# Reordering tile-1 transposes and pair products ahead of the previous chunk's MLP in a raw-semaphore DLRM tower

A Trainium2 kernel in raw Bass, reviewed for correctness before it was run.

## The reference

~~~python
import numpy as np
import jax
import jax.numpy as jnp
def _softmax(x, axis=-1):
    return jax.nn.softmax(x, axis=axis)
def _gelu(x):
    return jax.nn.gelu(x, approximate=True)
def _silu(x):
    return jax.nn.silu(x)
def _sigmoid(x):
    return jax.nn.sigmoid(x)
def _layernorm(x, axis=-1, eps=1e-05):
    m = jnp.mean(x, axis=axis, keepdims=True)
    v = jnp.var(x, axis=axis, keepdims=True)
    return (x - m) / jnp.sqrt(v + eps)
def _scatter_add(tgt, idx, src, axis=0):
    return tgt.at[idx].add(src)
def _segment_sum(src, seg, n):
    return jax.ops.segment_sum(src, seg, n)
kernel_name = 'mk_dlrm_tower_d1_rec_r8_6eff44'
def setup_inputs(seed: int=0):
    np.random.seed(seed)
    _w = jnp.asarray
    def _rec_inputs():
        import jax
        import jax.numpy as jnp
        _tk = jax.random.key(seed)
        ids = jnp.stack([jax.random.randint(jax.random.fold_in(_tk, 200 + f), (2048,), 0, v, jnp.int32) for f, v in enumerate([1000, 1000, 12500, 1000, 1000, 1250, 1000, 125000, 12500, 1000, 1000, 12500, 12500, 1000, 1250, 1000, 1000, 12500, 1250, 1000, 1250, 1000, 1250, 1000, 1000, 1250])], axis=1)
        tbl_0 = 0.05 * jax.random.normal(jax.random.fold_in(_tk, 500 + 0), (1000, 128), jnp.float32)
        tbl_1 = 0.05 * jax.random.normal(jax.random.fold_in(_tk, 500 + 1), (1000, 128), jnp.float32)
        tbl_2 = 0.05 * jax.random.normal(jax.random.fold_in(_tk, 500 + 2), (12500, 128), jnp.float32)
        tbl_3 = 0.05 * jax.random.normal(jax.random.fold_in(_tk, 500 + 3), (1000, 128), jnp.float32)
        tbl_4 = 0.05 * jax.random.normal(jax.random.fold_in(_tk, 500 + 4), (1000, 128), jnp.float32)
        tbl_5 = 0.05 * jax.random.normal(jax.random.fold_in(_tk, 500 + 5), (1250, 128), jnp.float32)
        tbl_6 = 0.05 * jax.random.normal(jax.random.fold_in(_tk, 500 + 6), (1000, 128), jnp.float32)
        tbl_7 = 0.05 * jax.random.normal(jax.random.fold_in(_tk, 500 + 7), (125000, 128), jnp.float32)
        tbl_8 = 0.05 * jax.random.normal(jax.random.fold_in(_tk, 500 + 8), (12500, 128), jnp.float32)
        tbl_9 = 0.05 * jax.random.normal(jax.random.fold_in(_tk, 500 + 9), (1000, 128), jnp.float32)
        tbl_10 = 0.05 * jax.random.normal(jax.random.fold_in(_tk, 500 + 10), (1000, 128), jnp.float32)
        tbl_11 = 0.05 * jax.random.normal(jax.random.fold_in(_tk, 500 + 11), (12500, 128), jnp.float32)
        tbl_12 = 0.05 * jax.random.normal(jax.random.fold_in(_tk, 500 + 12), (12500, 128), jnp.float32)
        tbl_13 = 0.05 * jax.random.normal(jax.random.fold_in(_tk, 500 + 13), (1000, 128), jnp.float32)
        tbl_14 = 0.05 * jax.random.normal(jax.random.fold_in(_tk, 500 + 14), (1250, 128), jnp.float32)
        tbl_15 = 0.05 * jax.random.normal(jax.random.fold_in(_tk, 500 + 15), (1000, 128), jnp.float32)
        tbl_16 = 0.05 * jax.random.normal(jax.random.fold_in(_tk, 500 + 16), (1000, 128), jnp.float32)
        tbl_17 = 0.05 * jax.random.normal(jax.random.fold_in(_tk, 500 + 17), (12500, 128), jnp.float32)
        tbl_18 = 0.05 * jax.random.normal(jax.random.fold_in(_tk, 500 + 18), (1250, 128), jnp.float32)
        tbl_19 = 0.05 * jax.random.normal(jax.random.fold_in(_tk, 500 + 19), (1000, 128), jnp.float32)
        tbl_20 = 0.05 * jax.random.normal(jax.random.fold_in(_tk, 500 + 20), (1250, 128), jnp.float32)
        tbl_21 = 0.05 * jax.random.normal(jax.random.fold_in(_tk, 500 + 21), (1000, 128), jnp.float32)
        tbl_22 = 0.05 * jax.random.normal(jax.random.fold_in(_tk, 500 + 22), (1250, 128), jnp.float32)
        tbl_23 = 0.05 * jax.random.normal(jax.random.fold_in(_tk, 500 + 23), (1000, 128), jnp.float32)
        tbl_24 = 0.05 * jax.random.normal(jax.random.fold_in(_tk, 500 + 24), (1000, 128), jnp.float32)
        tbl_25 = 0.05 * jax.random.normal(jax.random.fold_in(_tk, 500 + 25), (1250, 128), jnp.float32)
        _rk = jax.random.fold_in(_tk, 7)
        r_dense_output = -0.000520686 + 1.00062 * jax.random.normal(jax.random.fold_in(_rk, 101), (2048, 128), jnp.float32)
        W_top1 = 0.0405887 * jax.random.normal(jax.random.fold_in(_tk, 801), (607, 512), jnp.float32)
        W_top2 = 0.0441942 * jax.random.normal(jax.random.fold_in(_tk, 802), (512, 256), jnp.float32)
        W_top3 = 0.0625 * jax.random.normal(jax.random.fold_in(_tk, 803), (256, 1), jnp.float32)
        b_top1 = jnp.zeros((512,), jnp.float32)
        b_top2 = jnp.zeros((256,), jnp.float32)
        return (r_dense_output, ids, tbl_0, tbl_1, tbl_2, tbl_3, tbl_4, tbl_5, tbl_6, tbl_7, tbl_8, tbl_9, tbl_10, tbl_11, tbl_12, tbl_13, tbl_14, tbl_15, tbl_16, tbl_17, tbl_18, tbl_19, tbl_20, tbl_21, tbl_22, tbl_23, tbl_24, tbl_25, W_top1, b_top1, W_top2, b_top2, W_top3)
    r_dense_output, ids, tbl_0, tbl_1, tbl_2, tbl_3, tbl_4, tbl_5, tbl_6, tbl_7, tbl_8, tbl_9, tbl_10, tbl_11, tbl_12, tbl_13, tbl_14, tbl_15, tbl_16, tbl_17, tbl_18, tbl_19, tbl_20, tbl_21, tbl_22, tbl_23, tbl_24, tbl_25, W_top1, b_top1, W_top2, b_top2, W_top3 = _rec_inputs()
    def _L0_rec_setup():
        import jax, jax.numpy as jnp
        import numpy as np
        B, NUM_SPARSE, D = (2048, 26, 128)
        key = jax.random.key(seed)
        k1, k2 = jax.random.split(key)
        dense_output = jax.random.normal(k1, (B, D), dtype=jnp.float32)
        embeddings = jax.random.normal(k2, (B, NUM_SPARSE, D), dtype=jnp.float32)
        return {'dense_output': dense_output, 'embeddings': embeddings}
    _L0_rec_all = _L0_rec_setup()
    _L0_rec_in = {k: v for k, v in _L0_rec_all.items() if k in ()}
    del _L0_rec_all
    return {'r_dense_output': r_dense_output, 'ids': ids, 'tbl_0': tbl_0, 'tbl_1': tbl_1, 'tbl_2': tbl_2, 'tbl_3': tbl_3, 'tbl_4': tbl_4, 'tbl_5': tbl_5, 'tbl_6': tbl_6, 'tbl_7': tbl_7, 'tbl_8': tbl_8, 'tbl_9': tbl_9, 'tbl_10': tbl_10, 'tbl_11': tbl_11, 'tbl_12': tbl_12, 'tbl_13': tbl_13, 'tbl_14': tbl_14, 'tbl_15': tbl_15, 'tbl_16': tbl_16, 'tbl_17': tbl_17, 'tbl_18': tbl_18, 'tbl_19': tbl_19, 'tbl_20': tbl_20, 'tbl_21': tbl_21, 'tbl_22': tbl_22, 'tbl_23': tbl_23, 'tbl_24': tbl_24, 'tbl_25': tbl_25, 'W_top1': W_top1, 'b_top1': b_top1, 'W_top2': W_top2, 'b_top2': b_top2, 'W_top3': W_top3}
def reference(r_dense_output, ids, tbl_0, tbl_1, tbl_2, tbl_3, tbl_4, tbl_5, tbl_6, tbl_7, tbl_8, tbl_9, tbl_10, tbl_11, tbl_12, tbl_13, tbl_14, tbl_15, tbl_16, tbl_17, tbl_18, tbl_19, tbl_20, tbl_21, tbl_22, tbl_23, tbl_24, tbl_25, W_top1, b_top1, W_top2, b_top2, W_top3):
    import jax
    import jax.numpy as jnp
    def _L0_rec_ref(dense_output, embeddings):
        import jax, jax.numpy as jnp
        import numpy as np
        B, NUM_SPARSE, D = (2048, 26, 128)
        combined = jnp.concatenate([dense_output[:, None, :], embeddings], axis=1)
        interactions = jnp.einsum('bfd,bgd->bfg', combined, combined)
        F = combined.shape[1]
        iu, ju = jnp.triu_indices(F, k=1)
        interactions_flat = interactions[:, iu, ju]
        return jnp.concatenate([dense_output, interactions_flat], axis=1)
    e = jnp.stack([tbl_0[ids[:, 0]], tbl_1[ids[:, 1]], tbl_2[ids[:, 2]], tbl_3[ids[:, 3]], tbl_4[ids[:, 4]], tbl_5[ids[:, 5]], tbl_6[ids[:, 6]], tbl_7[ids[:, 7]], tbl_8[ids[:, 8]], tbl_9[ids[:, 9]], tbl_10[ids[:, 10]], tbl_11[ids[:, 11]], tbl_12[ids[:, 12]], tbl_13[ids[:, 13]], tbl_14[ids[:, 14]], tbl_15[ids[:, 15]], tbl_16[ids[:, 16]], tbl_17[ids[:, 17]], tbl_18[ids[:, 18]], tbl_19[ids[:, 19]], tbl_20[ids[:, 20]], tbl_21[ids[:, 21]], tbl_22[ids[:, 22]], tbl_23[ids[:, 23]], tbl_24[ids[:, 24]], tbl_25[ids[:, 25]]], axis=1)
    z = _L0_rec_ref(r_dense_output, e)
    z = z.reshape(z.shape[0], -1)
    h = jnp.concatenate([z, r_dense_output], axis=1)
    h = jnp.maximum(h @ W_top1 + b_top1, 0.0)
    h = jnp.maximum(h @ W_top2 + b_top2, 0.0)
    y = h @ W_top3
    return y
_drawn_inputs = setup_inputs
def setup_inputs(seed=0):
    import zlib
    import numpy as np
    out = dict(_drawn_inputs(seed))
    spreads = {'b_top1': (0.0, 0.1), 'b_top2': (0.0, 0.1)}
    factors = {}
    for name, (base, spread) in spreads.items():
        noise = np.random.default_rng([zlib.crc32(name.encode()), seed]).standard_normal(out[name].shape)
        drawn = base * np.exp(spread * noise) if base else spread * noise
        out[name] = jnp.asarray(drawn.astype(out[name].dtype))
    for name, factor in factors.items():
        out[name] = (out[name] * factor).astype(out[name].dtype)
    return out
~~~

## The kernel before

This version passed the check below.

~~~python
import concourse.bass as bass
from concourse import mybir
from contextlib import ExitStack
P = 128
QUAD = 32
B, D = 2048, 128
SPARSE = 26
F = SPARSE + 1
PAIRS = F * (F - 1) // 2
G = F - 1
N1, N2 = 512, 256
TILES = 2
CHUNK = TILES * P
CHUNKS = B // CHUNK
BANK = 512
LOOKUPS = [1, 2, 4, 5, 7, 10, 20]
VOCAB, VK = 1000, 8
VP = VOCAB // VK
U = len(LOOKUPS)
PARTS = 2
ONEHOTS = 3
SG = BANK // CHUNK
SGROUPS = [list(range(u, min(U, u + SG))) for u in range(0, U, SG)]
NS = len(SGROUPS)
TGROUPS = [[0, 3, 6, 9], [8, 11, 14, 17], [12, 15, 18, 21], [13, 16, 19, 22], [23, 24, 25, 26]]
NT = len(TGROUPS)
XSLOTS = [s for slots in TGROUPS for s in slots]
assert sorted(XSLOTS + LOOKUPS) == list(range(F)) and XSLOTS[0] == 0
FEATURES = [("lookup", 0), ("lookup", 1)]
for n in range(max(NT, U - 2)):
    FEATURES += [(0, n)] * (n < NT) + [("lookup", n + 2)] * (n + 2 < U)
FILL_ORDER = FEATURES + [(1, t) for t in range(NT)]
FILLS = len(FILL_ORDER)
SQ = P // QUAD
MB = 4
BANKS = 2
PG_SAMPLES = BANKS * MB * SQ
PGROUPS = P // PG_SAMPLES
DVE_QUADRANTS, ACT_QUADRANTS = (0, 1, 2), (3,)
MIXED = [("transpose", 0), ("transpose", 1)]
for n in range(max(NT - 2, PGROUPS)):
    MIXED += [("products", n)] * (n < PGROUPS) + [("transpose", n + 2)] * (n + 2 < NT)
KP = -(-PAIRS // P)
NB1, NB2 = N1 // P, N2 // P
def k_rows(i):
    return min(P, PAIRS - i * P)
def packs():
    row = 0
    for p in range(F - 1):
        g = p + 1
        while g < F:
            n = min(F - g, P - row % P)
            yield p, g, n, row
            g, row = g + n, row + n
PACKS = list(packs())
def step_slice(slots):
    step = slots[1] - slots[0] if len(slots) > 1 else 1
    return slice(slots[0], slots[-1] + 1, step)
def uses_before(c, i, n, buffers):
    if i >= buffers:
        return c * n + i - buffers + 1
    return (c - 1) * n + n - (n - 1 - i) % buffers
def dlrm_tower(nc, dense, ids, tables, w_top1, b_top1, w_top2, b_top2, w_top3, out):
    fp32 = mybir.dt.float32
    fp32r = mybir.dt.float32r
    fp16 = mybir.dt.float16
    i32 = mybir.dt.int32
    ALU = mybir.AluOpType
    ACT = mybir.ActivationFunctionType
    with ExitStack() as ctx:
        def sbuf(name, shape, dt=fp32):
            return ctx.enter_context(nc.sbuf_tensor(name, shape, dt))
        def psum(name, shape):
            return ctx.enter_context(nc.psum_tensor(name, shape, fp32))
        def sem(name):
            return ctx.enter_context(nc.semaphore(name))
        idx = [sbuf(f"idx{h}", [P, SPARSE], i32) for h in range(TILES)]
        lidx = sbuf("lidx", [P, TILES, SPARSE], i32)
        lidx16 = sbuf("lidx16", [P, TILES, SPARSE], fp16)
        lidx_all = sbuf("lidx_all", [P, U, CHUNK], fp16)
        X = [sbuf(f"X{h}", [P, len(XSLOTS), D]) for h in range(TILES)]
        XT = sbuf("XT", [D, TILES, P, QUAD])
        XD = sbuf("XD", [D, CHUNK])
        scratch = sbuf("scratch", [P, G * CHUNK])
        I = scratch[0:QUAD, :].rearrange("p (g b) -> p g b", g=G)
        STAGES = G * CHUNK // (VK * D)
        tbl32 = [scratch[0:VP, i * VK * D:(i + 1) * VK * D].rearrange("p (k d) -> p k d", k=VK)
                 for i in range(STAGES)]
        XP = sbuf("XP", [P, KP, CHUNK])
        W1 = sbuf("W1", [P, KP, N1])
        W1D = sbuf("W1D", [D, 2, N1])
        W2 = sbuf("W2", [P, NB1, N2])
        W3 = sbuf("W3", [P, NB2])
        b1 = sbuf("b1", [P, NB1])
        b2 = sbuf("b2", [P, NB2])
        h1 = sbuf("h1", [P, NB1, CHUNK])
        h2 = sbuf("h2", [P, NB2, CHUNK])
        y = sbuf("y", [1, CHUNK])
        ident = sbuf("ident", [P, P])
        ident16 = sbuf("ident16", [P, P], fp16)
        tbl = sbuf("tbl", [VP, U, PARTS, VK, D], fp32r)
        rows32 = sbuf("rows32", [VP, VK], i32)
        rows = sbuf("rows", [VP, VK], fp16)
        onehot = [sbuf(f"onehot{i}", [VP, VK, CHUNK], fp32r) for i in range(ONEHOTS)]
        Fps = psum("Fps", [P, 2, BANK])
        Gps = psum("Gps", [P, 2, BANKS, BANK])
        Hps = psum("Hps", [P, 2, BANK])
        idx_landed = [sem(f"idx_landed{h}") for h in range(TILES)]
        lidx_landed = sem("lidx_landed")
        dense_landed = [sem(f"dense_landed{h}") for h in range(TILES)]
        x_landed = [[sem(f"x_landed{h}_{t}") for t in range(NT)] for h in range(TILES)]
        gathers_begun = sem("gathers_begun")
        tbl_landed = [sem(f"tbl_landed{i}") for i in range(STAGES)]
        tbl_hi = sem("tbl_hi")
        tbl_lo = sem("tbl_lo")
        w1_landed = sem("w1_landed")
        w1d_landed = sem("w1d_landed")
        w1d_summed = sem("w1d_summed")
        mlp_landed = sem("mlp_landed")
        pads_zeroed = sem("pads_zeroed")
        consts = sem("consts")
        ident16_ready = sem("ident16_ready")
        rows_ready = sem("rows_ready")
        lidx16_ready = sem("lidx16_ready")
        spread = sem("spread")
        spread_out = sem("spread_out")
        onehot_ready = sem("onehot_ready")
        looked_up = sem("looked_up")
        transposed = sem("transposed")
        lookups_out = sem("lookups_out")
        transposes_out = sem("transposes_out")
        xd_ready = sem("xd_ready")
        products_done = sem("products_done")
        pairs_dve = sem("pairs_dve")
        pairs_act = sem("pairs_act")
        packed = sem("packed")
        l1_done = sem("l1_done")
        h1_ready = sem("h1_ready")
        l2_done = sem("l2_done")
        h2_ready = sem("h2_ready")
        l3_done = sem("l3_done")
        y_ready = sem("y_ready")
        y_stored = sem("y_stored")
        def t_count(c, h, t):
            return (c * TILES + h) * NT + t + 1
        def p_count(c, h, k):
            return (c * TILES + h) * PGROUPS + k + 1
        def products_of_quadrant(c, h, k, q):
            b0 = h * P + k * PG_SAMPLES
            dst = I[0:G, :, b0:b0 + PG_SAMPLES].rearrange("p g (a m s) -> p a m s g", a=BANKS, m=MB)
            src = Gps[QUAD * q:QUAD * q + G, k % 2, :, 0:MB * SQ * G].rearrange(
                "p a (m s g) -> p a m s g", m=MB, s=SQ)
            return dst[:, :, :, q, :], src[:, :, :, q, :]
        block = ctx.enter_context(nc.Block())
        @block.sync
        def _(sp):
            def load_tile(c, h, first=False):
                part = bass.ds(c * CHUNK + h * P if first else sp.snap(c * CHUNK + h * P), P)
                if not first:
                    sp.wait_ge(transposed, t_count(c - 1, h, NT - 1))
                sp.dma_start(idx[h][:, :], ids[part, :]).then_inc(idx_landed[h], 16)
                sp.dma_start(X[h][:, 0, :], dense[part, :]).then_inc(dense_landed[h], 16)
            def load_lookup_indices(c, first=False):
                part = bass.ds(c * CHUNK if first else sp.snap(c * CHUNK), CHUNK)
                if not first:
                    sp.wait_ge(lidx16_ready, c)
                sp.dma_start(lidx[:, :, :], ids[part, :].rearrange("(t p) f -> p t f", p=P)
                             ).then_inc(lidx_landed, 16)
            def pack(c):
                sp.wait_ge(pairs_dve, p_count(c, 1, PGROUPS - 1))
                sp.wait_ge(pairs_act, p_count(c, 1, PGROUPS - 1))
                for p, g, n, row in PACKS:
                    at = row % P
                    sp.dma_start(XP[at:at + n, row // P, :],
                                 I[p:p + 1, g - 1:g - 1 + n, :]).then_inc(packed, 16)
            load_tile(0, 0, True)
            load_lookup_indices(0, True)
            for u in range(U):
                if u >= STAGES:
                    sp.wait_ge(tbl_lo, u - STAGES + 1)
                sp.dma_start(tbl32[u % STAGES], tables[LOOKUPS[u] - 1].rearrange("(p k) d -> p k d", k=VK)
                             ).then_inc(tbl_landed[u % STAGES], 16)
                if u == 1:
                    load_tile(0, 1, True)
                    load_lookup_indices(1)
            sp.dma_start(W1[:, 0:KP - 1, :], w_top1[D:D + (KP - 1) * P, :].rearrange("(k p) n -> p k n", p=P)
                         ).then_inc(w1_landed, 16)
            sp.dma_start(W1[0:k_rows(KP - 1), KP - 1, :], w_top1[D + (KP - 1) * P:D + PAIRS, :]
                         ).then_inc(w1_landed, 16)
            for k in range(2):
                sp.dma_start(W1D[:, k, :], w_top1[k * (D + PAIRS):k * (D + PAIRS) + D, :]).then_inc(w1d_landed, 16)
            sp.dma_start(W2[:, :, :], w_top2.rearrange("(k p) n -> p k n", p=P)).then_inc(mlp_landed, 16)
            with nc.allow_non_contiguous_dma(reason="1024 values in all, once"):
                sp.dma_start(b1[:, :], b_top1.rearrange("(k p) -> p k", p=P)).then_inc(mlp_landed, 16)
                sp.dma_start(b2[:, :], b_top2.rearrange("(k p) -> p k", p=P)).then_inc(mlp_landed, 16)
                sp.dma_start(W3[:, :], w_top3.rearrange("(k p) o -> p (k o)", p=P)).then_inc(mlp_landed, 16)
            load_tile(1, 0)
            load_tile(1, 1)
            with sp.Fori(1, CHUNKS - 1) as c:
                load_lookup_indices(c + 1)
                pack(c - 1)
                load_tile(c + 1, 0)
                load_tile(c + 1, 1)
            pack(CHUNKS - 2)
            pack(CHUNKS - 1)
        @block.gpsimd
        def _(pool):
            pool.memset(ident[:, :], 0.0).then_inc(consts, 1)
            pool.iota(rows32[:, :], pattern=[[1, VK]], base=0, channel_multiplier=VK).then_inc(consts, 1)
            pool.wait_ge(consts, 2)
            pool.affine_select(out=ident[:, :], in_=ident[:, :], compare_op=ALU.not_equal, fill=1.0,
                               base=0, pattern=[[-1, P]], channel_multiplier=1).then_inc(consts, 1)
            def gather_tile(c, h):
                pool.wait_ge(idx_landed[h], (c + 1) * 16)
                pool.sem_inc(gathers_begun, 1)
                for t, slots in enumerate(TGROUPS):
                    for s in slots:
                        if s:
                            pool.indirect_dma_start(
                                X[h][:, XSLOTS.index(s), :], None, tables[s - 1][:, :],
                                bass.IndirectOffsetOnAxis(idx[h][:, s - 1:s], 0)).then_inc(x_landed[h][t], 16)
            gather_tile(0, 0)
            gather_tile(0, 1)
            with pool.Fori(1, CHUNKS) as c:
                gather_tile(c, 0)
                gather_tile(c, 1)
        @block.scalar
        def _(act):
            def spread_indices_out(c):
                for o, us in enumerate(SGROUPS):
                    act.wait_ge(spread, c * NS + o + 1)
                    n = len(us)
                    act.activation(lidx_all[:, us[0]:us[0] + n, :],
                                   Hps[:, o % 2, 0:n * CHUNK].rearrange("p (u b) -> p u b", u=n),
                                   ACT.Copy).then_inc(spread_out, 1)
            def lookup_out(c, u, first):
                if u == 0 and not first:
                    act.wait_ge(products_done, p_count(c - 1, 1, PGROUPS - 1))
                    act.wait_ge(xd_ready, c * TILES)
                act.wait_ge(looked_up, c * U + u + 1)
                src = Fps[:, FILL_ORDER.index(("lookup", u)) % 2, 0:CHUNK].rearrange("d (h b) -> d h b", h=TILES)
                act.activation(XT[:, :, :, LOOKUPS[u]], src, ACT.Copy).then_inc(lookups_out, 1)
            def transpose_out(c, h, t):
                act.wait_ge(transposed, t_count(c, h, t))
                slots = TGROUPS[t]
                act.activation(XT[:, h, :, step_slice(slots)],
                               Fps[:, FILL_ORDER.index((h, t)) % 2, 0:len(slots) * P].rearrange(
                                   "d (f b) -> d b f", f=len(slots)), ACT.Copy).then_inc(transposes_out, 1)
            def features_out(c, first=False):
                for kind, n in FEATURES:
                    if kind == "lookup":
                        lookup_out(c, n, first)
                    else:
                        transpose_out(c, 0, n)
            def pairs_out(c, h, k):
                act.wait_ge(products_done, p_count(c, h, k))
                for q in ACT_QUADRANTS:
                    dst, src = products_of_quadrant(c, h, k, q)
                    last = act.activation(dst, src, ACT.Copy)
                last.then_inc(pairs_act, 1)
            def tile1_and_pairs_out(c):
                for what, n in MIXED:
                    if what == "transpose":
                        transpose_out(c, 1, n)
                    else:
                        pairs_out(c, 0, n)
            def mlp_out(c, first=False):
                for n in range(NB1):
                    act.wait_ge(l1_done, c * NB1 + n + 1)
                    act.activation(h1[:, n, :], Hps[:, n % 2, 0:CHUNK], ACT.Relu,
                                   bias=b1[:, n:n + 1]).then_inc(h1_ready, 1)
                for m in range(NB2):
                    act.wait_ge(l2_done, c * NB2 + m + 1)
                    act.activation(h2[:, m, :], Hps[:, m, 0:CHUNK], ACT.Relu,
                                   bias=b2[:, m:m + 1]).then_inc(h2_ready, 1)
                rows_out = bass.ds(c * CHUNK if isinstance(c, int) else act.snap(c * CHUNK), CHUNK)
                if not first:
                    act.wait_ge(y_stored, c * 16)
                act.wait_ge(l3_done, c + 1)
                act.activation(y[:, :], Hps[0:1, 0, 0:CHUNK], ACT.Copy).then_inc(y_ready, 1)
                act.wait_ge(y_ready, c + 1)
                act.dma_start(out[rows_out, :].rearrange("b o -> o b"), y[:, :]).then_inc(y_stored, 16)
            for u in range(U):
                act.wait_ge(tbl_landed[u % STAGES], 16 * (u // STAGES + 1))
                act.activation(tbl[:, u, 0, :, :], tbl32[u % STAGES], ACT.Copy).then_inc(tbl_hi, 1)
                if u == 0:
                    spread_indices_out(0)
            features_out(0, True)
            spread_indices_out(1)
            tile1_and_pairs_out(0)
            for k in range(PGROUPS):
                pairs_out(0, 1, k)
            features_out(1)
            spread_indices_out(2)
            act.wait_ge(mlp_landed, 4 * 16)
            mlp_out(0, True)
            tile1_and_pairs_out(1)
            with act.Fori(2, CHUNKS - 1) as c:
                for k in range(PGROUPS):
                    pairs_out(c - 1, 1, k)
                features_out(c)
                spread_indices_out(c + 1)
                mlp_out(c - 1)
                tile1_and_pairs_out(c)
            for k in range(PGROUPS):
                pairs_out(CHUNKS - 2, 1, k)
            features_out(CHUNKS - 1)
            mlp_out(CHUNKS - 2)
            tile1_and_pairs_out(CHUNKS - 1)
            for k in range(PGROUPS):
                pairs_out(CHUNKS - 1, 1, k)
            mlp_out(CHUNKS - 1)
            act.wait_ge(y_stored, CHUNKS * 16)
        @block.vector
        def _(dve):
            def convert_indices(c):
                dve.wait_ge(lidx_landed, (c + 1) * 16)
                dve.tensor_copy(lidx16[:, :, :], lidx[:, :, :]).then_inc(lidx16_ready, 1)
            def one_hot(c, u, first=False):
                dve.wait_ge(spread_out, c * NS + u // SG + 1)
                if not (first and u < ONEHOTS):
                    dve.wait_ge(looked_up, uses_before(c, u, U, ONEHOTS))
                index = lidx_all[0:VP, u:u + 1, :].to_broadcast([VP, VK, CHUNK])
                row = rows[:, :].unsqueeze(2).to_broadcast([VP, VK, CHUNK])
                dve.tensor_tensor(onehot[u % ONEHOTS][:, :, :], index, row, ALU.is_equal
                                  ).then_inc(onehot_ready, 1)
            def one_hots(c, first=False):
                for u in range(ONEHOTS, U):
                    one_hot(c, u, first)
            def dense_out(c, h, first=False):
                if h == 0 and not first:
                    dve.wait_ge(l1_done, c * NB1)
                dve.wait_ge(transposes_out, t_count(c, h, 0))
                dve.tensor_copy(XD[:, h * P:(h + 1) * P], XT[:, h, :, 0]).then_inc(xd_ready, 1)
            def pairs_out(c, h, k):
                dve.wait_ge(products_done, p_count(c, h, k))
                for q in DVE_QUADRANTS:
                    dst, src = products_of_quadrant(c, h, k, q)
                    last = dve.tensor_copy(dst, src)
                last.then_inc(pairs_dve, 1)
            def tile_pairs_out(c, h, first=False):
                dense_out(c, h, first)
                for k in range(PGROUPS):
                    pairs_out(c, h, k)
            def first_one_hots(c):
                for u in range(ONEHOTS):
                    one_hot(c, u)
            dve.memset(XT[:, :, :, F:QUAD], 0.0).then_inc(pads_zeroed, 1)
            dve.wait_ge(consts, 3)
            dve.tensor_copy(ident16[:, :], ident[:, :]).then_inc(ident16_ready, 1)
            convert_indices(0)
            dve.tensor_copy(rows[:, :], rows32[:, :]).then_inc(rows_ready, 1)
            dve.wait_ge(rows_ready, 1)
            for u in range(U):
                dve.wait_ge(tbl_hi, u + 1)
                dve.tensor_tensor(tbl[:, u, 1, :, :], tbl32[u % STAGES], tbl[:, u, 0, :, :],
                                  ALU.subtract).then_inc(tbl_lo, 1)
                if u < ONEHOTS:
                    one_hot(0, u, True)
            dve.wait_ge(w1d_landed, 2 * 16)
            dve.tensor_tensor(W1D[:, 0, :], W1D[:, 0, :], W1D[:, 1, :], ALU.add).then_inc(w1d_summed, 1)
            one_hots(0, True)
            convert_indices(1)
            first_one_hots(1)
            tile_pairs_out(0, 0, True)
            with dve.Fori(1, CHUNKS - 1) as c:
                tile_pairs_out(c - 1, 1)
                one_hots(c)
                convert_indices(c + 1)
                first_one_hots(c + 1)
                tile_pairs_out(c, 0)
            tile_pairs_out(CHUNKS - 2, 1)
            one_hots(CHUNKS - 1)
            tile_pairs_out(CHUNKS - 1, 0)
            tile_pairs_out(CHUNKS - 1, 1)
        @block.tensor
        def _(pe):
            def spread_indices(c):
                pe.wait_ge(lidx16_ready, c + 1)
                if isinstance(c, int) and c in (1, 2):
                    pe.wait_ge(spread_out, c * NS)
                elif not (isinstance(c, int) and c == 0):
                    pe.wait_ge(y_ready, c - 2)
                for o, us in enumerate(SGROUPS):
                    if o >= 2:
                        pe.wait_ge(spread_out, c * NS + o - 1)
                    for u in us:
                        for h in range(TILES):
                            at = (u - us[0]) * CHUNK + h * P
                            index = lidx16[:, h, LOOKUPS[u] - 1:LOOKUPS[u]].to_broadcast([P, P])
                            last = pe.matmul(Hps[:, o % 2, at:at + P], index, ident16[:, :], start=True, stop=True)
                    last.then_inc(spread, 1)
            def wait_for_bank(c, i, first):
                if first and i < 2:
                    return
                former, c0 = (i - 2, c) if i >= 2 else (FILLS - 1 - (FILLS - 1 - i) % 2, c - 1)
                kind, n = FILL_ORDER[former]
                if kind == "lookup":
                    pe.wait_ge(lookups_out, c0 * U + n + 1)
                else:
                    pe.wait_ge(transposes_out, t_count(c0, kind, n))
            def look_up(c, u, first):
                i = FILL_ORDER.index(("lookup", u))
                wait_for_bank(c, i, first)
                pe.wait_ge(onehot_ready, c * U + u + 1)
                if first:
                    pe.wait_ge(tbl_lo, u + 1)
                for k in range(VK):
                    for part in range(PARTS):
                        last = pe.matmul(Fps[:, i % 2, 0:CHUNK], tbl[:, u, part, k, :], onehot[u % ONEHOTS][:, k, :],
                                         start=(k == 0 and part == 0), stop=(k == VK - 1 and part == PARTS - 1))
                last.then_inc(looked_up, 1)
            def transpose_group(c, h, t):
                i = FILL_ORDER.index((h, t))
                slots = TGROUPS[t]
                if t == 0:
                    pe.wait_ge(dense_landed[h], 16 * (c + 1))
                pe.wait_ge(x_landed[h][t], 16 * sum(s > 0 for s in slots) * (c + 1))
                wait_for_bank(c, i, False)
                for n, s in enumerate(slots):
                    last = pe.transpose(Fps[:, i % 2, n * P:(n + 1) * P], X[h][:, XSLOTS.index(s), :], ident[:, :])
                last.then_inc(transposed, 1)
            def features(c, first=False):
                for kind, n in FEATURES:
                    if kind == "lookup":
                        look_up(c, n, first)
                    else:
                        transpose_group(c, 0, n)
            def products(c, h, k, first=False):
                if k == 0:
                    pe.wait_ge(lookups_out, (c + 1) * U)
                    pe.wait_ge(transposes_out, t_count(c, h, NT - 1))
                if not (first and k < 2):
                    pe.wait_ge(pairs_dve, p_count(c, h, k) - 2)
                    pe.wait_ge(pairs_act, p_count(c, h, k) - 2)
                for m in range(BANKS * MB):
                    b = k * PG_SAMPLES + m * SQ
                    at = (m % MB) * SQ * G
                    last = pe.matmul(Gps[:, k % 2, m // MB, at:at + SQ * G],
                                     XT[:, h, b:b + SQ, :], XT[:, h, b:b + SQ, 1:F], start=True, stop=True)
                last.then_inc(products_done, 1)
            def tile1_and_products(c, first=False):
                for what, n in MIXED:
                    if what == "transpose":
                        transpose_group(c, 1, n)
                    else:
                        products(c, 0, n, first)
            def mlp(c, last_two=False):
                pe.wait_ge(packed, 16 * len(PACKS) * (c + 1))
                pe.wait_ge(xd_ready, (c + 1) * TILES)
                for n in range(NB1):
                    if n == 0 and not last_two:
                        pe.wait_ge(spread_out, (c + 3) * NS)
                    if n == 0 and last_two:
                        pe.wait_ge(y_ready, c)
                    if n >= 2:
                        pe.wait_ge(h1_ready, c * NB1 + n - 1)
                    cols = slice(n * P, (n + 1) * P)
                    for i in range(KP):
                        pe.matmul(Hps[:, n % 2, 0:CHUNK], W1[0:k_rows(i), i, cols], XP[0:k_rows(i), i, :],
                                  start=(i == 0), stop=False)
                    pe.matmul(Hps[:, n % 2, 0:CHUNK], W1D[:, 0, cols], XD[:, :],
                              start=False, stop=True).then_inc(l1_done, 1)
                for m in range(NB2):
                    pe.wait_ge(h1_ready, (c + 1) * NB1 - (1 - m))
                    for k in range(NB1):
                        if m == 0 and k == NB1 - 1:
                            pe.wait_ge(h1_ready, (c + 1) * NB1)
                        last = pe.matmul(Hps[:, m, 0:CHUNK], W2[:, k, m * P:(m + 1) * P], h1[:, k, :],
                                         start=(k == 0), stop=(k == NB1 - 1))
                    last.then_inc(l2_done, 1)
                pe.wait_ge(h2_ready, (c + 1) * NB2)
                for m in range(NB2):
                    last = pe.matmul(Hps[0:1, 0, 0:CHUNK], W3[:, m:m + 1], h2[:, m, :],
                                     start=(m == 0), stop=(m == NB2 - 1))
                last.then_inc(l3_done, 1)
            pe.wait_ge(ident16_ready, 1)
            spread_indices(0)
            features(0, True)
            spread_indices(1)
            pe.wait_ge(pads_zeroed, 1)
            tile1_and_products(0, True)
            for k in range(PGROUPS):
                products(0, 1, k)
            features(1)
            spread_indices(2)
            pe.wait_ge(w1_landed, 2 * 16)
            pe.wait_ge(w1d_summed, 1)
            pe.wait_ge(mlp_landed, 4 * 16)
            mlp(0)
            tile1_and_products(1)
            with pe.Fori(2, CHUNKS - 1) as c:
                for k in range(PGROUPS):
                    products(c - 1, 1, k)
                features(c)
                spread_indices(c + 1)
                mlp(c - 1)
                tile1_and_products(c)
            for k in range(PGROUPS):
                products(CHUNKS - 2, 1, k)
            features(CHUNKS - 1)
            mlp(CHUNKS - 2, True)
            tile1_and_products(CHUNKS - 1)
            for k in range(PGROUPS):
                products(CHUNKS - 1, 1, k)
            mlp(CHUNKS - 1, True)
_INS = (['r_dense_output', 'ids'] + [f'tbl_{i}' for i in range(SPARSE)]
        + ['W_top1', 'b_top1', 'W_top2', 'b_top2', 'W_top3'])
def kernel(**inputs):
    import numpy as _np
    import concourse.bacc as _bacc
    from concourse import mybir as _mybir
    from concourse.bass_utils import run_bass_kernel_spmd as _run
    nc = _bacc.Bacc("TRN2", target_bir_lowering=False, num_devices=1)
    arrays, args = {}, []
    for name in _INS:
        a = _np.ascontiguousarray(inputs[name])
        arrays[f"in_{name}_dram"] = a
        args.append(nc.dram_tensor(f"in_{name}_dram", a.shape, _mybir.dt.from_np(a.dtype), kind="ExternalInput").ap())
    out = nc.dram_tensor("out_0_dram", (B, 1), _mybir.dt.float32, kind="ExternalOutput").ap()
    dlrm_tower(nc, args[0], args[1], args[2:2 + SPARSE], *args[2 + SPARSE:], out)
    r = _run(nc, [arrays], core_ids=[0])
    return r.results[0]["out_0_dram"]
~~~

## The change

The change hides the latency of packing the pair products behind tensor work. Chunk c's tile-1 transposes and tile-0 products now run on the tensor engine before chunk c-1's MLP, so the packing DMAs have longer to land before the MLP waits for them. The scalar engine's evacuations follow the same order. The vector engine copies its pair products before the dense columns, because the dense copy waits for the MLP's first layer, and the last chunk gets its own order.

~~~diff
--- before.py
+++ after.py
@@ -291,23 +291,26 @@
             for k in range(PGROUPS):
                 pairs_out(0, 1, k)
             features_out(1)
             spread_indices_out(2)
+            tile1_and_pairs_out(1)
             act.wait_ge(mlp_landed, 4 * 16)
             mlp_out(0, True)
-            tile1_and_pairs_out(1)
             with act.Fori(2, CHUNKS - 1) as c:
                 for k in range(PGROUPS):
                     pairs_out(c - 1, 1, k)
                 features_out(c)
                 spread_indices_out(c + 1)
+                tile1_and_pairs_out(c)
                 mlp_out(c - 1)
-                tile1_and_pairs_out(c)
             for k in range(PGROUPS):
                 pairs_out(CHUNKS - 2, 1, k)
             features_out(CHUNKS - 1)
             mlp_out(CHUNKS - 2)
-            tile1_and_pairs_out(CHUNKS - 1)
+            for k in range(PGROUPS):
+                pairs_out(CHUNKS - 1, 0, k)
+            for t in range(NT):
+                transpose_out(CHUNKS - 1, 1, t)
             for k in range(PGROUPS):
                 pairs_out(CHUNKS - 1, 1, k)
             mlp_out(CHUNKS - 1)
             act.wait_ge(y_stored, CHUNKS * 16)
@@ -338,11 +341,11 @@
                     dst, src = products_of_quadrant(c, h, k, q)
                     last = dve.tensor_copy(dst, src)
                 last.then_inc(pairs_dve, 1)
             def tile_pairs_out(c, h, first=False):
-                dense_out(c, h, first)
                 for k in range(PGROUPS):
                     pairs_out(c, h, k)
+                dense_out(c, h, first)
             def first_one_hots(c):
                 for u in range(ONEHOTS):
                     one_hot(c, u)
             dve.memset(XT[:, :, :, F:QUAD], 0.0).then_inc(pads_zeroed, 1)
@@ -483,25 +486,28 @@
             for k in range(PGROUPS):
                 products(0, 1, k)
             features(1)
             spread_indices(2)
+            tile1_and_products(1)
             pe.wait_ge(w1_landed, 2 * 16)
             pe.wait_ge(w1d_summed, 1)
             pe.wait_ge(mlp_landed, 4 * 16)
             mlp(0)
-            tile1_and_products(1)
             with pe.Fori(2, CHUNKS - 1) as c:
                 for k in range(PGROUPS):
                     products(c - 1, 1, k)
                 features(c)
                 spread_indices(c + 1)
+                tile1_and_products(c)
                 mlp(c - 1)
-                tile1_and_products(c)
             for k in range(PGROUPS):
                 products(CHUNKS - 2, 1, k)
             features(CHUNKS - 1)
             mlp(CHUNKS - 2, True)
-            tile1_and_products(CHUNKS - 1)
+            for k in range(PGROUPS):
+                products(CHUNKS - 1, 0, k)
+            for t in range(NT):
+                transpose_group(CHUNKS - 1, 1, t)
             for k in range(PGROUPS):
                 products(CHUNKS - 1, 1, k)
             mlp(CHUNKS - 1, True)
 _INS = (['r_dense_output', 'ids'] + [f'tbl_{i}' for i in range(SPARSE)]
~~~

## The check

The check is the build for the chip, then a run in the instruction-level simulator with its race detector on. The run must end, and the outputs must be finite and agree with the reference within bounds. The ways it can end:

A. it passes
B. a data race: two accesses to the same memory (SBUF, PSUM or DRAM) that nothing orders, a PSUM bank conflict among them
C. a semaphore race: a wait that different increments can meet, or an increment or clear that is not ordered with a wait and can change what the wait sees
D. deadlock or hang: instructions wait on each other for ever, whether the build finds the cycle, the simulator stops, or the run times out
E. NaN or inf turns up in an output or on the way
F. wrong values: finite, but they differ from the reference by more than the check allows
G. a read of memory that was never written or still holds another tile's data, or an access out of bounds
H. the build refuses the kernel: no space, an operand or instruction that the hardware rules do not allow, or a check of the builder such as low-precision accumulation
I. the chip stops the program with an error

## The review, before the run

**`I`, the pair buffer (highest risk).**
- `I` is one view of `scratch`, `[32, 26, 256]`, with no second copy.
- Writers are both `pairs_out` functions, on ACT and DVE. For tile h they fill columns `h * P` to `h * P + 127` on partitions 0-25.
- The reader is `pack(c)`: 28 DMAs that each read `I[p:p+1, g-1:g-1+n, :]`, which is all 256 columns.
- Their completion is counted in `packed`. Its only wait is in `mlp`: `pe.wait_ge(packed, 16 * len(PACKS) * (c + 1))`.

Before the change, the paths that put that wait ahead of chunk c's writes included these:
- PE ran `mlp(c - 1)` and then `tile1_and_products(c)`, so `products_done` for (c,0,k) implied that pack(c-1) had landed.
- DVE ran `dense_out(c, 0)` first, which waits `l1_done, c * NB1`.

Both of these are now gone. PE runs `tile1_and_products(c)` before `mlp(c - 1)`, and `dense_out` follows the pair copies.

For c = 1:
- pack(0) starts once `pairs_dve` and `pairs_act` reach 8.
- `products(1, 0, 0)` needs pairs >= 7, and k = 1 needs >= 8.
- `pairs_out(1, 0, 0)` waits only for `products_done` >= 9, then writes columns 0-31.
- The wait for `packed` >= 448 comes later, in `mlp(0)`.

Other possible paths from pack(0)'s completion to those writes:
- `spread_indices(2)` waits `lidx16_ready` and `spread_out`, and the index load behind them is issued before pack(0).
- In the loop, `y_ready, c - 2` inside `spread_indices(c + 1)` evaluates to c-1, which proves only mlp(c-2) and so pack(c-2).
- `load_tile(c + 1, ·)` follows pack(c-1) in SP order, but being issued is not being complete. Chunk c's tiles were issued before pack(c-1).

Nothing orders these reads and writes for c = 1 to 6. The lookups probably take longer than the packing, so the values may come out right, but a detector that follows ordering should report it. Chunk 7 still runs `mlp(CHUNKS - 2, True)` before its products and is ordered.

**XP.** pack(c) needs pairs(c,1,3), whose products follow mlp(c-1) on PE. Safe.

**XD.** `dense_out(c, 0)` still waits `l1_done, c * NB1`, and mlp(c) waits `xd_ready, (c + 1) * TILES`. Safe.

**XT.** `lookup_out` for u = 0 waits for the previous chunk's last product and for `xd_ready, c * TILES`. That covers the later dense read. Safe.

**Fps.** There are 17 fills. `wait_for_bank` follows FILL_ORDER, and the fill order is unchanged, including chunk 7's transposes after its products. Safe.

**Gps.** The "count minus 2" waits still release the bank two groups back. Safe.

**Hps.** mlp(c-1) waits `spread_out` of (c+2)*4, so spread(c+1) is out. The next spread waits for y of the MLP run before it. Safe.

**Deadlock.**
- DVE finishes pairs(c,0) before its `l1_done` wait, so PE can finish those products and reach mlp(c-1).
- mlp(c-1) needs dense(c-1,1), which DVE ran earlier in the same trip.
- SP reaches pack(c-1) after `lidx16_ready` c+1, which DVE supplied one trip before.
- ACT follows the same new order as PE.
- In the last chunk, both engines run mlp(6), pairs (7,0), transposes (7,1), pairs (7,1), mlp(7). No cycle was found.

**Semaphores.** pack(c) cannot issue before mlp(c-1) passes its wait, so `packed` is never fed by two chunks across one wait. `x_landed` and `idx_landed` are still gated by `transposed`.

**Scratch start-up.** The first pair writes follow all lookups, which wait `tbl_lo`, so staged tables are read before `I` overlays them. Safe.

**Shapes, dtypes, numerics.** None is touched.

**Least trusted place:** `tile1_and_products(c)` ahead of `mlp(c - 1)`, with a single `I` and no wait on `packed` before its writers.

Chances: A 6%, B 89%, C 1%, D 2%, E 0%, F 2%, G 0%, H 0%, I 0%.
Forecast: B

## The result

The version failed with a data race.

~~~text
RaceCondition: Single-core race (core 0)
WRITE(scratch) without proper synchronization with prior op READ(scratch) that updates packed to 16, but this WRITE only waited on packed >= 0. The prior op is SDMA packets on HWDGE queue of SP (qSPDynamicHW) engines 0,1,2,3,4,5,6,7,8,9,10,11,12 (#26 on engine 0).
Prior Instruction I-108 :  SP DMACopy wait:S[pairs_act]>=R[SP_tmp_104] out=[dt.float32@XP_set:[[768, 26], [1, 1], [1, 256]]] in=[dt.float32@scratch_set:[[6656, 1], [256, 26], [1, 256]]] queue=qSPDynamicHW mode=Copy oob_is_err=True cce_op=AluOpType.bypass single_packet=False ant_dge_precooked=False  update:S[packed]+=16
Current Instruction I-1096 : DVE TensorCopy wait:S[products_done]>=R[DVE_tmp_1093] out=[dt.float32@scratch_set:[[6656, 26], [4, 8], [256, 26]]] in=[dt.float32@Gps_set:[[2048, 26], [512, 2], [104, 4], [1, 26]]] 
~~~

## The repair

A later version passed the same check. Against the failing version:

~~~diff
--- before.py
+++ after.py
@@ -253,6 +253,8 @@
                     else:
                         transpose_out(c, 0, n)
             def pairs_out(c, h, k):
+                if h == 0 and k == 0 and not (isinstance(c, int) and c == 0):
+                    act.wait_ge(packed, 16 * len(PACKS) * c)
                 act.wait_ge(products_done, p_count(c, h, k))
                 for q in ACT_QUADRANTS:
                     dst, src = products_of_quadrant(c, h, k, q)
@@ -336,6 +338,8 @@
                 dve.wait_ge(transposes_out, t_count(c, h, 0))
                 dve.tensor_copy(XD[:, h * P:(h + 1) * P], XT[:, h, :, 0]).then_inc(xd_ready, 1)
             def pairs_out(c, h, k):
+                if h == 0 and k == 0 and not (isinstance(c, int) and c == 0):
+                    dve.wait_ge(packed, 16 * len(PACKS) * c)
                 dve.wait_ge(products_done, p_count(c, h, k))
                 for q in DVE_QUADRANTS:
                     dst, src = products_of_quadrant(c, h, k, q)
~~~

## Which parts matter

Each of these was run through the same check:

- only the part of the repair at lines 256 to 256 (from `act.wait_ge(products_done, p_count(c, h, k))`) of the failing version: failed with a data race, as before
- only the part of the repair at lines 339 to 339 (from `dve.wait_ge(products_done, p_count(c, h, k))`) of the failing version: failed with a data race, as before

## Why

**The fault.** `I` is one view of `scratch`, with no second copy. `pack(c)` reads all 256 columns of it with 28 DMAs. ACT and DVE write it again in `pairs_out` for the next chunk. Each DMA adds 16 to `packed`, and the failing version waits on `packed` only in `mlp`: `pe.wait_ge(packed, 16 * len(PACKS) * (c + 1))`.

Before the change, PE ran `mlp(c - 1)` and then `tile1_and_products(c)`. So `products_done` for chunk c implied that pack(c-1) had landed. DVE also ran `dense_out(c, h, first)` before its pair copies, and for h = 0 that waits `l1_done, c * NB1`, which `mlp(c - 1)` supplies. The change moved `mlp` behind the products and `dense_out` behind the copies, so for chunks 1 to 6 both orderings vanished.

**The order of events, with c = 1.**
- pack(0) starts when `pairs_dve` and `pairs_act` reach 8.
- PE's `products(1, 0, 0)` needs both at 7, and k = 1 needs 8. Neither needs `packed`.
- `pairs_out(1, 0, 0)` needs only `products_done` >= 9, then overwrites `I`.
- PE reaches `packed` >= 448 afterwards, in `mlp(0)`.

**The message.** The reading DMA brings `packed` to 16 and moves 26 rows into `XP`. That is the first entry of `PACKS` (p = 0, g = 1, n = 26), issued by pack(0). The writer is a DVE TensorCopy into `scratch` that waits only on `products_done` and has "only waited on packed >= 0". Pair copies of chunk 0 precede pack(0). Those of chunk 1, tile 1 follow `mlp(0)` on PE and would know `packed` >= 448. The writer therefore belongs to chunk 1, tile 0. Its group k cannot be read from the text.

**The repair.** Both engines gain `wait_ge(packed, 16 * len(PACKS) * c)` before the first tile-0 copy of chunks 1 to 7. The value 448c counts every DMA of pack(0) to pack(c-1). Program order carries the wait to the engine's later copies of that chunk. pack(c) cannot lift the count early, because it waits for pair copies that come after this wait. This is a true ordering, not a silenced check.

The waits add no cycle: pack(c-1) needs the pair copies of chunk c-1 and nothing from chunk c's pairs. The repaired version passed.

**In this repair both waits are needed.** Each alone failed with a data race. The code gives the reason. PE couples the two engines only two groups back: `products(c, 0, 2)` waits for both engines' group 0. With the ACT wait alone, DVE's groups 0 and 1 stay unordered; with the DVE wait alone, ACT's do. The messages of those two runs are not printed, so which accesses they named is not shown.

**Not involved.**
- The last chunk's new order still runs `mlp(CHUNKS - 2, True)` before its products, so that chunk was already ordered and the new wait is redundant there.
- Moving `dense_out` back would not be a repair. DVE would stand at `dense_out(1, 0)` waiting for `l1_done` from `mlp(0)`. On PE, `mlp(0)` follows `products(1, 0, 2)`, which waits for DVE's group 0 behind that same `dense_out`. By this count it deadlocks (not run).

**Not settled.** Whether any byte was overwritten before its read in the failing run is not shown. An alternative, two copies of `I`, was not run and its space was not counted.

## On a chip

Yes, it could do harm: for chunks 1 to 6 nothing in the code holds a tile-0 pair copy of chunk c until pack(c-1) has read its row, so `XP` could take the next chunk's products and give wrong outputs with no error. The Trainium skill's "DMA: Bandwidth & Descriptors" gives the completion semaphore as the ordering a kernel author has, and here no wait for pack(c-1)'s full count stands before those writers. Whether the lookups usually delay the copies long enough to hide this is not shown.

## The review in hindsight

The review chose B and named the cause. The deciding step was to list the readers and writers of the single buffer `I`, find that the only wait on `packed` was in `mlp`, and see that the two listed paths to it had been moved. It then worked c = 1 with numbers: pack(0) at 8, products at 7 and 8, the copy at `products_done` >= 9, and `packed` >= 448 only afterwards. The message matches that: pack(0)'s first DMA against a DVE copy that knew only `packed` >= 0.

It also closed the tempting substitutes. It showed that `y_ready, c - 2` proves only pack(c-2), and that a load's merely being issued after pack(c-1) in SP order does not prove completion. It correctly exempted chunk 7.

Its remark that the lookups "probably take longer than the packing" is a guess about time that no run above tests; the forecast did not rest on it. It treated ACT and DVE together and did not say that a wait on one of the two engines alone leaves a race, which the runs of the parts show.

## What to carry to other kernels

When a change moves a consumer's wait later in an engine's order, list every buffer whose reuse relied on that wait indirectly, not only the data the consumer reads. For a single-copy buffer drained by DMA and rewritten by compute engines, require that the DMA's completion is proved before the next write, as here by a wait on its full completion count; DMAs issued earlier in a queue are not thereby complete. If two engines write the buffer, check the ordering for each one: here a wait on either engine alone still raced.
